# Final group, vector engine: where the per-unit spike comparisons of the last feed-forward group take their input, and the waits around them

A Trainium2 kernel in raw Bass, reviewed for correctness before it was run.

## The reference

~~~python
import numpy as np
import jax
import jax.numpy as jnp
def _softmax(x, axis=-1):
    return jax.nn.softmax(x, axis=axis)
def _gelu(x):
    return jax.nn.gelu(x, approximate=True)
def _silu(x):
    return jax.nn.silu(x)
def _sigmoid(x):
    return jax.nn.sigmoid(x)
def _layernorm(x, axis=-1, eps=1e-05):
    m = jnp.mean(x, axis=axis, keepdims=True)
    v = jnp.var(x, axis=axis, keepdims=True)
    return (x - m) / jnp.sqrt(v + eps)
def _scatter_add(tgt, idx, src, axis=0):
    return tgt.at[idx].add(src)
def _segment_sum(src, seg, n):
    return jax.ops.segment_sum(src, seg, n)
kernel_name = 'mk_flamingo_gated_d1_seqx_r2_d42bd2'
def setup_inputs(seed: int=0):
    np.random.seed(seed)
    _w = jnp.asarray
    def _rec_inputs():
        import jax
        import jax.numpy as jnp
        _rk = jax.random.key(seed)
        x = 0.001912 + 0.9994 * jax.random.normal(jax.random.fold_in(_rk, 1), (8, 224, 512), jnp.float32)
        _lenS = 224 - jax.random.randint(jax.random.fold_in(_rk, 7), (8,), 0, max(1, 224 // 4) + 1, jnp.int32)
        _lenS2 = 750 - jax.random.randint(jax.random.fold_in(_rk, 8), (8,), 0, max(1, 750 // 4) + 1, jnp.int32)
        _ctx_1024P = jax.random.normal(jax.random.fold_in(_rk, 11), (8, 16, 512), jnp.float32)
        _ctx_1024c = jax.random.dirichlet(jax.random.fold_in(_rk, 511), 0.3 * jnp.ones((16,), jnp.float32), (8, 750))
        _ctx_1024t = jnp.einsum('bsk,bkd->bsd', _ctx_1024c, _ctx_1024P)
        _ctx_1024t = _ctx_1024t * jax.lax.rsqrt(jnp.mean(jnp.square(_ctx_1024t)) + 1e-12) * 0.953939
        ctx_1024 = -0.000125008 + 0.999885 * (_ctx_1024t + 0.3 * jax.random.normal(jax.random.fold_in(_rk, 611), (8, 750, 512), jnp.float32))
        _g = jax.random.normal(jax.random.fold_in(_rk, 9001), (2, 1), jnp.float32)
        _g = jnp.sign(_g) * jnp.maximum(jnp.abs(_g), 1.0) + (_g == 0) * 1.0
        g_xattn = _g[0]
        g_ffn = _g[1]
        return (x, ctx_1024, g_xattn, g_ffn)
    x, ctx_1024, g_xattn, g_ffn = _rec_inputs()
    def _L0_xattn_setup():
        import jax, jax.numpy as jnp
        import numpy as np
        D_MODEL = 512
        D_HEAD = 64
        NHEADS = 8
        IN_DIM = D_HEAD * NHEADS
        EPS = 1e-05
        def layernorm(x, g, b):
            mu = jnp.mean(x, axis=-1, keepdims=True)
            var = jnp.var(x, axis=-1, keepdims=True)
            return (x - mu) * jax.lax.rsqrt(var + EPS) * g + b
        key = jax.random.key(seed)
        ks = jax.random.split(key, 8)
        B, M, L = (4, 4096, 64)
        x = jax.random.normal(ks[0], (B, M, D_MODEL), dtype=jnp.float32)
        latents = jax.random.normal(ks[1], (B, L, D_MODEL), dtype=jnp.float32)
        s = 1.0 / np.sqrt(D_MODEL)
        Wq = jax.random.normal(ks[2], (D_MODEL, IN_DIM), dtype=jnp.float32) * s
        Wkv = jax.random.normal(ks[3], (D_MODEL, 2 * IN_DIM), dtype=jnp.float32) * s
        Wout = jax.random.normal(ks[4], (IN_DIM, D_MODEL), dtype=jnp.float32) * (1.0 / np.sqrt(IN_DIM))
        gm = jnp.ones((D_MODEL,), jnp.float32)
        bm = jnp.zeros((D_MODEL,), jnp.float32)
        gl = jnp.ones((D_MODEL,), jnp.float32)
        bl = jnp.zeros((D_MODEL,), jnp.float32)
        return {'x': x, 'latents': latents, 'Wq': Wq, 'Wkv': Wkv, 'Wout': Wout, 'gm': gm, 'bm': bm, 'gl': gl, 'bl': bl}
    _L0_xattn_all = _L0_xattn_setup()
    _L0_xattn_in = {k: v for k, v in _L0_xattn_all.items() if k in ('Wq', 'Wkv', 'Wout', 'gm', 'bm', 'gl', 'bl')}
    del _L0_xattn_all
    def _L0_ffn_setup():
        import jax, jax.numpy as jnp
        import numpy as np
        import math
        BETA = 0.9
        THRESHOLD = 1.0
        NUM_STEPS = 5
        ALPHA = 2.0
        @jax.custom_vjp
        def spike_fn(u):
            return (u > 0).astype(u.dtype)
        def _spike_fwd(u):
            return (spike_fn(u), u)
        def _spike_bwd(u, g):
            s = jnp.pi / 2.0 * ALPHA * u
            return (g * (ALPHA / 2.0) / (1.0 + s * s),)
        spike_fn.defvjp(_spike_fwd, _spike_bwd)
        key = jax.random.key(seed)
        k1, k2, k3 = jax.random.split(key, 3)
        n_embd = 512
        x = jax.random.normal(k1, (4, 1024, n_embd), dtype=jnp.float32)
        W_fc = jax.random.normal(k2, (4 * n_embd, n_embd), dtype=jnp.float32) / math.sqrt(n_embd)
        W_proj = jax.random.normal(k3, (n_embd, 4 * n_embd), dtype=jnp.float32) / math.sqrt(4 * n_embd)
        return {'x': x, 'W_fc': W_fc, 'W_proj': W_proj}
    _L0_ffn_all = _L0_ffn_setup()
    _L0_ffn_in = {k: v for k, v in _L0_ffn_all.items() if k in ('W_fc', 'W_proj')}
    del _L0_ffn_all
    return {'x': x, 'ctx_1024': ctx_1024, 'g_xattn': g_xattn, 'g_ffn': g_ffn, 'L0_xattn_Wq': _L0_xattn_in['Wq'], 'L0_xattn_Wkv': _L0_xattn_in['Wkv'], 'L0_xattn_Wout': _L0_xattn_in['Wout'], 'L0_xattn_gm': _L0_xattn_in['gm'], 'L0_xattn_bm': _L0_xattn_in['bm'], 'L0_xattn_gl': _L0_xattn_in['gl'], 'L0_xattn_bl': _L0_xattn_in['bl'], 'L0_ffn_W_fc': _L0_ffn_in['W_fc'], 'L0_ffn_W_proj': _L0_ffn_in['W_proj']}
def reference(x, ctx_1024, g_xattn, g_ffn, L0_xattn_Wq, L0_xattn_Wkv, L0_xattn_Wout, L0_xattn_gm, L0_xattn_bm, L0_xattn_gl, L0_xattn_bl, L0_ffn_W_fc, L0_ffn_W_proj):
    import jax
    import jax.numpy as jnp
    def _L0_xattn_ref(x, latents, Wq, Wkv, Wout, gm, bm, gl, bl):
        import jax, jax.numpy as jnp
        import numpy as np
        D_MODEL = 512
        D_HEAD = 64
        NHEADS = 8
        IN_DIM = D_HEAD * NHEADS
        EPS = 1e-05
        def layernorm(x, g, b):
            mu = jnp.mean(x, axis=-1, keepdims=True)
            var = jnp.var(x, axis=-1, keepdims=True)
            return (x - mu) * jax.lax.rsqrt(var + EPS) * g + b
        scale = D_HEAD ** (-0.5)
        xn = layernorm(x, gm, bm)
        ln = layernorm(latents, gl, bl)
        q = ln @ Wq
        kv_input = jnp.concatenate([xn, ln], axis=-2)
        kv = kv_input @ Wkv
        k, v = jnp.split(kv, 2, axis=-1)
        def heads(t):
            B, S, _ = t.shape
            return t.reshape(B, S, NHEADS, D_HEAD).transpose(0, 2, 1, 3)
        q, k, v = (heads(q), heads(k), heads(v))
        q = q / scale
        sim = jnp.einsum('bhid,bhjd->bhij', q, k)
        sim = sim - jax.lax.stop_gradient(jnp.max(sim, axis=-1, keepdims=True))
        attn = jax.nn.softmax(sim, axis=-1)
        out = jnp.einsum('bhij,bhjd->bhid', attn, v)
        B, H, L, dh = out.shape
        out = out.transpose(0, 2, 1, 3).reshape(B, L, H * dh)
        return out @ Wout
    def _L0_ffn_ref(x, W_fc, W_proj):
        import jax, jax.numpy as jnp
        import numpy as np
        import math
        BETA = 0.9
        THRESHOLD = 1.0
        NUM_STEPS = 5
        ALPHA = 2.0
        @jax.custom_vjp
        def spike_fn(u):
            return (u > 0).astype(u.dtype)
        def _spike_fwd(u):
            return (spike_fn(u), u)
        def _spike_bwd(u, g):
            s = jnp.pi / 2.0 * ALPHA * u
            return (g * (ALPHA / 2.0) / (1.0 + s * s),)
        spike_fn.defvjp(_spike_fwd, _spike_bwd)
        h = jnp.square(jax.nn.relu(jnp.einsum('bsd,fd->bsf', x, W_fc)))
        y = jnp.einsum('bsf,df->bsd', h, W_proj)
        def step(mem, _):
            reset = jax.lax.stop_gradient(spike_fn(mem - THRESHOLD))
            mem_new = BETA * mem + y - reset * THRESHOLD
            spk = spike_fn(mem_new - THRESHOLD)
            return (mem_new, spk)
        mem0 = jnp.zeros_like(y)
        _, spks = jax.lax.scan(step, mem0, None, length=NUM_STEPS)
        return jnp.sum(spks, axis=0) / NUM_STEPS
    x = x + jnp.tanh(g_xattn[0]) * _L0_xattn_ref(ctx_1024, _layernorm(x, axis=-1), L0_xattn_Wq, L0_xattn_Wkv, L0_xattn_Wout, L0_xattn_gm, L0_xattn_bm, L0_xattn_gl, L0_xattn_bl)
    x = x + jnp.tanh(g_ffn[0]) * _L0_ffn_ref(_layernorm(x, axis=-1), L0_ffn_W_fc, L0_ffn_W_proj)
    return x
_drawn_inputs = setup_inputs
def setup_inputs(seed=0):
    import zlib
    import numpy as np
    out = dict(_drawn_inputs(seed))
    spreads = {'L0_xattn_gm': (1.0, 0.2),
     'L0_xattn_bm': (0.0, 0.1),
     'L0_xattn_gl': (1.0, 0.2),
     'L0_xattn_bl': (0.0, 0.1)}
    factors = {}
    for name, (base, spread) in spreads.items():
        noise = np.random.default_rng([zlib.crc32(name.encode()), seed]).standard_normal(out[name].shape)
        drawn = base * np.exp(spread * noise) if base else spread * noise
        out[name] = jnp.asarray(drawn.astype(out[name].dtype))
    for name, factor in factors.items():
        out[name] = (out[name] * factor).astype(out[name].dtype)
    return out
~~~

## The kernel before

This version passed the check below.

Parts that the change does not touch are left out, as marked.

~~~python
from contextlib import ExitStack
import numpy as np
import concourse.bass as bass
from concourse import mybir
F32 = mybir.dt.float32
F32R = mybir.dt.float32r
BF16 = mybir.dt.bfloat16
ALU = mybir.AluOpType
ACT = mybir.ActivationFunctionType
AX = mybir.AxisListType
P = 128
EPS = 1e-5
LOWEST = -3.0e38
BETA = 0.9
THRESHOLD = 1.0
STEPS = 5
def spike_levels():
    beta, threshold = np.float32(BETA), np.float32(THRESHOLD)
    def spikes(y):
        mem, n = np.float32(0.0), 0
        for _ in range(STEPS):
            reset = threshold if mem > threshold else np.float32(0.0)
# ... lines 23 to 25 left out
    levels = []
    for i in range(1, STEPS + 1):
        lo, hi = 0, int(np.float32(2.0 * THRESHOLD).view(np.uint32))
        while hi - lo > 1:
# ... lines 30 to 36 left out
LEVELS = spike_levels()
def flamingo_block(nc, x, ctx_in, g_xattn, g_ffn, Wq, Wkv, Wout, gm, bm, gl, bl, WfcT, WprojT, out):
    B, L, D = x.shape
    T = ctx_in.shape[1]
    F = WfcT.shape[1]
    DH = 64
    HEADS = D // DH
    DC = D // P
    LT = L // 2
    CTX_TILES = 6
    CT = (T - 4 * P) // 2
    TILES = CTX_TILES + 2
    KEYS = T + L
    HALF = 512
    XO = 2
    XS = 8
    LINE = 16
    PAIRS = HEADS // 2
    SQ = 32
    QB = 2 * L // SQ
    QSCALE = float(DH) ** 0.5
    VOFF = 96
    HP = P // 2
    ROWS = [P] * 4 + [CT] * 2 + [LT] * 2
    AT = [sum(ROWS[:t]) for t in range(TILES)]
    OUT_ROWS = (P, L - P)
    XW = 1024
    STEPS_S = TILES // 2
    COPIES = 2 * STEPS_S
    FOLDS = 2 * (STEPS_S - 1)
    VF = 6
    VL = TILES - VF
    GROUP_AT = [0, 4 * P, KEYS]
    PASSES = ((0, 0), (0, 1), (1, 0))
    TG = 512
    GROUPS = -(-B * L // TG)
    LAST_TG = B * L - (GROUPS - 1) * TG
    FC = F // P
    assert 4 * P + 2 * CT == T and CT <= P and XS + KEYS + XO <= XW and HALF == 4 * P and D == 512
    assert 0 < LAST_TG <= TG // 2 and DC == 4 and LAST_TG % P == 0 and GROUPS == 4
    TOK = [TG, TG, LAST_TG, TG]
    NT = [n // P for n in TOK]
    T0 = [sum(NT[:g]) for g in range(GROUPS + 1)]
    FINAL = GROUPS - 1
    UNITS = [(0, 0, TG, 0), (1, 0, TG, 1), (2, 0, TG, 2), (3, 0, TG // 2, 3), (3, TG // 2, TG // 2, 0)]
    MOMENTS = [11, 11, 8]
    SMALL = TOK.index(LAST_TG)
    x_flat = x.rearrange("b l d -> (b l) d")
    out_flat = out.rearrange("b l d -> (b l) d")
    x1_dram = nc.dram_tensor("x1_scratch", (B * L, D), F32, kind="Internal").ap()
    keep = ExitStack()
    with keep:
        def sb(stack, name, shape, dt=F32):
            return stack.enter_context(nc.sbuf_tensor(name, shape, dt))
        def sem(name):
            return keep.enter_context(nc.semaphore(name))
# ... lines 93 to 111 left out
        score = keep.enter_context(nc.psum_tensor("score", [P, 4, 512], F32))
        work = [keep.enter_context(nc.psum_tensor(f"work{i}", [P, 512], F32)) for i in range(2)]
        maxes = keep.enter_context(nc.psum_tensor("maxes", [P, 512], F32))
        heads_out = keep.enter_context(nc.psum_tensor("heads_out", [P, 512], F32))
# ... lines 116 to 151 left out
        UPS = 6
        LAG = 2
        SLOTS = 8
        PIECES = [("up", j) for j in range(UPS)] + [("down", j) for j in range(UPS - LAG)]
# ... lines 156 to 158 left out
        AHEAD = 2 * UPS + 2
# ... lines 160 to 162 left out
        EARLY = 4
# ... lines 164 to 172 left out
        def z_bank(g, i):
            return score[:, i, :] if g == 0 else (work[0], work[1], maxes, heads_out)[i][:, :]
        def spike_bank(n):
            return (maxes, heads_out)[n % 2][:, 0:D // 2].bitcast(BF16)
# ... lines 177 to 179 left out
        def h_part(g, j, part):
            return wf[:, part, j, :] if g == FINAL else hT[:, j % 3, part, 0:TOK[g]]
        FIRST = [(0, 0), (1, 0), (0, 1), (1, 1), (0, 2), (1, 2), (2, 0), (2, 1)]
        FIRST_FREE = {(0, 2): 2, (1, 2): 3, (2, 1): 5}
        FIRST_SHIFTS = [(0, 0), (1, 0), (0, 2), (1, 2), (2, 0)]
        LATE_SHIFTS = [(2, 2), (3, 0), (3, 2)]
# ... lines 186 to 197 left out
        def tile_bank(t):
            return score[:, t % 4, :]
        def up_bank(j):
            return work[j % 2]
# ... lines 202 to 292 left out
        down_mm = sem("down_mm")
        y_mm = sem("y_mm")
        y_done = sem("y_done")
        lif = sem("lif")
        spk_done = sem("spk_done")
        step_spk = sem("step_spk")
        spkT_mm = sem("spkT_mm")
        fin_done = sem("fin_done")
# ... lines 301 to 306 left out
        EVEN = 112
        def first_tiles(lo, hi):
            return ctx_in[0, AT[lo]:AT[hi], :].rearrange("(t r) d -> r t d", r=ROWS[lo])
        LN_ACT = (0, 2, 5, 7)
        LN_POOL = (1, 3, 4, 6)
        bm_columns = gain[:, 1, :].rearrange("p (k o) -> p k o", o=1).to_broadcast([P, DC, P - LT])
        end_columns = gain[:, 1::2, :].rearrange("p v k -> p k v")
        ENDS = (slice(XS - XO, XS), slice(XS + KEYS, XS + KEYS + XO))
        NA = B
        staged = [vals[:, (i % 2) * DC:(i % 2 + 1) * DC, :] for i in range(4)]
        LIF_OPS = 2 * (STEPS - 1)
        def step_spikes(u):
            n = UNITS[u][2]
            place = ysmall[:, :] if u % 2 == 0 else h32[:, :, :].rearrange("p a t -> p (a t)")
            return place[:, 0:2 * n].bitcast(BF16).rearrange("p (k t) -> p k t", k=4)
        @block.sync
        def _(sp):
# ... lines 324 to 383 left out
            def store_units():
                cut = (DC - 1) * P
                rows = group_rows(out_flat, FINAL)
                sp.wait_ge(fin_done, T0[FINAL] + DC - 1)
                for i in range(2):
                    two = slice(2 * i, 2 * i + 2)
                    sp.dma_start(rows[:, two, 0:cut], fin[:, two, 0:cut]).then_inc(fin_out, 16)
                for i, part in enumerate((slice(0, 2), slice(2, 3), slice(3, 4))):
                    sp.wait_ge(fin_done, T0[FINAL] + DC + i)
                    sp.dma_start(rows[:, part, cut:D], fin[:, part, cut:D]).then_inc(fin_out, 16)
            def load_piece(n):
# ... lines 395 to 415 left out
            for g in range(1, GROUPS):
                if g < FINAL:
                    sp.wait_ge(zt_mm, T0[g + 1])
                    load_z(g + 1)
# ... lines 420 to 425 left out
        def _(pe):
# ... lines 427 to 434 left out
            def transposes(b, g, first=False):
                pe.wait_ge(ln_done, (b - 1) * TILES + 4 * (g + 1))
                for k in range(DC):
# ... lines 438 to 441 left out
                    for t in range(4 * g, 4 * g + 4):
                        at = AT[t] - GROUP_AT[g]
                        mm = pe.transpose(score[:, k, at:at + ROWS[t]], xin[0:ROWS[t], t, k * P:(k + 1) * P],
                                          ident[0:ROWS[t], 0:ROWS[t]])
                    mm.then_inc(tr_done, 1)
# ... lines 447 to 485 left out
            def scores(b, p, half, first=False, last=False):
# ... lines 487 to 489 left out
                for k in (2 * half, 2 * half + 1):
# ... lines 491 to 500 left out
                    for t in (2 * k, 2 * k + 1):
                        for n_, (i, j) in enumerate(PASSES):
                            for e in range(2):
                                rows = slice(e * DH, (e + 1) * DH)
                                mm = pe.matmul(score[0:ROWS[t], 2 * (k % 2) + e, t % 2 * L:(t % 2 + 1) * L],
                                               kst[rows, s, i, AT[t]:AT[t] + ROWS[t]], qst[rows, s, j, :],
                                               start=(n_ == 0), stop=(n_ == 2))
# ... lines 508 to 528 left out
            def totals(b, p, bank=heads_out):
# ... lines 530 to 536 left out
                mm.then_inc(pv_done, 1)
            def out_projection(b, *parts, bank=work, behind=None):
                for i in parts:
                    if i == 0:
                        pe.wait_ge(o_done, b * PAIRS + PAIRS)
                    if behind is not None:
                        done, n = behind
                        pe.wait_ge(done, n + i)
# ... lines 545 to 571 left out
            def down(g, j, ds=range(DC)):
# ... lines 573 to 577 left out
                for d in ds:
                    for m, (w, a_) in enumerate(PASSES):
                        mm = pe.matmul(score[:, d, 0:n], wp[:, w, j, d * P:(d + 1) * P], h_part(g, j, a_)[:, 0:n],
                                       start=(j == 0 and m == 0), stop=(j == FC - 1 and m == 2))
                    if j == FC - 1:
                        mm.then_inc(y_mm, 1)
                    elif d == DC - 1:
                        mm.then_inc(down_mm, 1)
# ... lines 586 to 698 left out
            def first_transposes(*ts):
                for t in ts:
# ... lines 701 to 706 left out
                    for k in range(DC):
                        if g == 1 and t == 4:
                            pe.wait_ge(xlo_done, k + 1)
                        mm = pe.transpose(score[:, k, at:at + ROWS[t]], xin[0:ROWS[t], t, k * P:(k + 1) * P],
                                          ident[0:ROWS[t], 0:ROWS[t]])
                        if t == 4 * g + 3:
# ... lines 713 to 801 left out
            def last_down(at, n, bank, backs):
                if bank == 0:
                    pe.wait_ge(y_done, FINAL * DC + 1)
                d = DC - 1
                for j in range(FC):
                    for m, (w, a_) in enumerate(PASSES):
                        mm = pe.matmul(score[:, bank, 0:n], wp[:, w, j, d * P:(d + 1) * P],
                                       h_part(FINAL, j, a_)[:, at:at + n],
                                       start=(j == 0 and m == 0), stop=(j == FC - 1 and m == 2))
                    if j == FC - 1:
                        mm.then_inc(y_mm, 1)
                    for u, after in backs:
                        if j == after:
                            unit_back(u)
            def spikes_back(g, *tiles):
                n = TOK[g]
                pe.wait_ge(spk_done, g * 2 + 2)
                if g == FINAL - 1:
                    pe.wait_ge(z_lo, T0[GROUPS])
                for i in tiles:
# ... lines 822 to 828 left out
            def unit_back(u):
                d, at, n, _ = UNITS[u]
                pe.wait_ge(spk_done, FINAL * 2 + (u + 1))
                pe.wait_ge(fin_done, T0[FINAL] + u - 1)
                last = spikes[:, d * TG + at:d * TG + at + n]
                bank = spike_bank(T0[FINAL] + u) if u == 0 else (maxes, heads_out)[(T0[FINAL] + u) % 2]
                if u > 0:
                    pe.wait_ge(step_spk, 4 * u)
                for i in range(n // P):
                    tile = slice(i * P, (i + 1) * P)
                    if u == 0:
                        mm = pe.transpose(bank[:, tile], last[:, tile], ident_b[:, :])
                    else:
                        for k in range(5):
                            mm = pe.matmul(bank[:, tile], step_spikes(u)[:, k, tile] if k < 4 else last[:, tile],
                                           ident_b[:, :], start=(k == 0), stop=(k == 4))
                mm.then_inc(spkT_mm, 1)
            def last_back():
                u = DC
                d, at, n, _ = UNITS[u]
                last = spikes[:, d * TG + at:d * TG + at + n]
                pe.wait_ge(fin_done, T0[FINAL] + u - 1)
                for k in range(5):
                    if k < 4:
                        pe.wait_ge(step_spk, 4 * (u - 1) + k + 1)
                    else:
                        pe.wait_ge(spk_done, FINAL * 2 + (u + 1))
                    for i, bank in enumerate(last_banks):
                        tile = slice(i * P, (i + 1) * P)
                        mm = pe.matmul(bank[:, 0:P], step_spikes(u)[:, k, tile] if k < 4 else last[:, tile],
                                       ident_b[:, :], start=(k == 0), stop=(k == 4))
                        if k == 4:
# ... lines 861 to 922 left out
        def _(act):
            def copy_scores(b, p, *steps, first=False):
# ... lines 925 to 927 left out
                for k in steps:
                    act.wait_ge(s_mm, (b * PAIRS + p) * STEPS_S + (k + 1))
                    r = ROWS[2 * k]
                    for e in range(2):
                        act.activation(probs[0:r, (2 * p + e) % 4, 2 * k * L:(2 * k + 2) * L],
                                       score[0:r, 2 * (k % 2) + e, 0:2 * L], ACT.Copy).then_inc(s_copied, 1)
            def exponentials(b, h):
                act.wait_ge(sub_done, b * HEADS + (h + 1))
# ... lines 936 to 984 left out
            def hi_chunks(b, g, *ks):
                for k in ks:
# ... lines 987 to 990 left out
                    if g == 0:
                        act.activation(xT[:, 0, k, XS:XS + HALF], score[:, k, 0:HALF], ACT.Copy,
                                       scale=gain[:, 0, k:k + 1]).then_inc(xhi_done, 1)
                    else:
                        act.activation(xT[:, 0, k, XS + HALF:XS + T], score[:, k, 0:2 * CT], ACT.Copy,
                                       scale=gain[:, 0, k:k + 1])
                        act.activation(xT[:, 0, k, XS + T:XS + KEYS], score[:, k, 2 * CT:2 * CT + L], ACT.Copy,
                                       scale=gain[:, 2, k:k + 1]).then_inc(xhi_done, 1)
            def heads_hi(b, p):
# ... lines 1000 to 1031 left out
            def squares(g, j):
# ... lines 1033 to 1035 left out
                act.activation(h32[:, j % 2, 0:n], relu[:, j % 2, 0:n], ACT.Square).then_inc(h_done, 1)
                if g < FINAL and j < 3:
                    act.wait_ge(y_mm, g * DC)
                elif g < FINAL:
                    act.wait_ge(down_mm, g * (FC - 1) + (j - 2))
                act.activation(h_part(g, j, 0), relu[:, j % 2, 0:n], ACT.Square).then_inc(h_hi, 1)
# ... lines 1042 to 1241 left out
            def take_y(g):
# ... lines 1243 to 1246 left out
                for d in range(DC):
                    act.wait_ge(y_mm, g * DC + (d + 1))
                    act.activation(y_at(g)[:, d * n:(d + 1) * n], score[:, d, 0:n], ACT.Copy).then_inc(y_done, 1)
            def group(g):
                for j in range(UPS if g == 0 else 0, FC):
# ... lines 1252 to 1263 left out
            def final_group():
                for j in range(FC):
                    relus(FINAL, j)
                    squares(FINAL, j)
                act.wait_ge(spk_done, FINAL * 2)
                for u, (d, at, n, bank) in enumerate(UNITS):
                    y = neuron[:, d * TG + at:d * TG + at + n]
                    act.wait_ge(y_mm, FINAL * DC + (u + 1))
                    act.activation(y, score[:, bank, 0:n], ACT.Copy).then_inc(y_done, 1)
            for g in range(FINAL):
                group(g)
            final_group()
        @block.vector
        def _(dve):
            def folds(b, p, *steps):
                n = (b * PAIRS + p) * FOLDS
                for k in steps:
                    dve.wait_ge(s_copied, (b * PAIRS + p) * COPIES + (2 * k + 2))
                    r = ROWS[2 * k]
                    for e in range(2):
                        other = probs[0:r, (2 * p + e) % 4, 0:2 * L] if k == 1 else top[0:r, e, :]
                        if k > 1:
                            dve.wait_ge(top_done, n + (2 * k - 3 + e))
                        dve.tensor_tensor(top[0:r, e, :], score[0:r, 2 * (k % 2) + e, 0:2 * L], other,
                                          ALU.max).then_inc(top_done, 1)
            def maxima(b, p):
# ... lines 1290 to 1372 left out
            def first_statistics(i):
# ... lines 1374 to 1384 left out
                dve.wait_ge(mv_done, ts[-1] + 1)
                dve.tensor_scalar(nmu[:, two], mv[:, two, 0], -1.0, None, ALU.mult)
                if i < 3:
                    dve.tensor_scalar(ve[:, two], mv[:, two, 1], EPS, None, ALU.add).then_inc(first_ve, 1)
                else:
                    dve.tensor_scalar(ve[:, two], mv[:, two, 1], 1.0 + EPS, EPS * EPS, ALU.mult,
                                      ALU.add).then_inc(first_ve, 1)
            def lo_chunks(b, g):
                for k in range(DC):
# ... lines 1394 to 1396 left out
                    for lo, hi, v in parts:
                        ins = dve.scalar_tensor_tensor(xT[:, 1, k, XS + lo:XS + hi], score[:, k, lo - at:hi - at],
                                                       gain[:, v, k:k + 1],
                                                       xT[:, 0, k, XS + lo:XS + hi].bitcast(F32),
# ... lines 1401 to 1483 left out
            def first_turn(b):
                maxima(b, 1)
                statistics(b + 1, 0)
                query_maxima(b, 1)
                kq_lo_parts(b, 2, 2)
                statistics(b + 1, 1)
                latent_values(b, 6)
                subtract(b, 2)
                latent_values(b, 7)
                subtract(b, 3)
                normalise(b, 0)
                folds(b, 2, 1)
                heads_lo(b, 0)
                kq_lo_parts(b, 3, 0)
                folds(b, 2, 2, 3)
                maxima(b, 2)
                kq_lo_parts(b, 3, 1)
                lo_chunks(b + 1, 0)
                query_maxima(b, 2)
                kq_lo_parts(b, 3, 2)
                lo_chunks(b + 1, 1)
                subtract(b, 4)
                kq_lo_parts(b + 1, 0, 0)
                folds(b, 3, 1)
                subtract(b, 5)
                kq_lo_parts(b + 1, 0, 1)
                normalise(b, 1)
            def turn(b):
                maxima(b, 1)
                query_maxima(b, 1)
                kq_lo_parts(b, 2, 2)
                latent_values(b, 6)
                subtract(b, 2)
                latent_values(b, 7)
                subtract(b, 3)
                normalise(b, 0)
                folds(b, 2, 1)
                kq_lo_parts(b, 3, 0)
                folds(b, 2, 2, 3)
                kq_lo_parts(b, 3, 1)
                kq_lo_parts(b, 3, 2)
                lo_chunks(b + 1, 0)
                maxima(b, 2)
                gated_residual(b - 1, 0)
                query_maxima(b, 2)
                lo_chunks(b + 1, 1)
                gated_residual(b - 1, 1)
                heads_lo(b, 0)
                subtract(b, 4)
                kq_lo_parts(b + 1, 0, 0)
                subtract(b, 5)
                normalise(b, 1)
                folds(b, 3, 1)
                kq_lo_parts(b + 1, 0, 1)
            def batch(b, first=False, ahead=True):
                if first:
                    first_turn(b)
                else:
                    turn(b)
                folds(b, 3, 2)
                kq_lo_parts(b + 1, 0, 2)
                folds(b, 3, 3)
                maxima(b, 3)
                kq_lo_parts(b + 1, 1, 0)
                heads_lo(b, 1)
                query_maxima(b, 3)
                kq_lo_parts(b + 1, 1, 1, 2)
                subtract(b, 6)
                subtract(b, 7)
                folds(b + 1, 0, 1)
                normalise(b, 2)
                if ahead:
                    statistics(b + 2, 0)
                folds(b + 1, 0, 2)
                kq_lo_parts(b + 1, 2, 0)
                heads_lo(b, 2)
                kq_lo_parts(b + 1, 2, 1)
                folds(b + 1, 0, 3)
                maxima(b + 1, 0)
                if ahead:
                    statistics(b + 2, 1)
                query_maxima(b + 1, 0)
                normalise(b, 3)
                subtract(b + 1, 0)
                folds(b + 1, 1, 1)
                heads_lo(b, 3)
                subtract(b + 1, 1)
                folds(b + 1, 1, 2, 3)
            def split_lo(i, w, *ks):
                for k in ks:
                    dve.wait_ge(w_hi, i * DC + (k + 1))
                    dve.scalar_tensor_tensor(w[:, 1, k, :], staged[i][:, k, :], QSCALE if i == 1 else 1.0,
                                             w[:, 0, k, :].bitcast(F32), ALU.mult, ALU.subtract).then_inc(w_lo[i], 1)
            dve.memset(ones[:, :], 1.0).then_inc(const_ready, 1)
            dve.memset(halfneg[:, :], -0.5).then_inc(const_ready, 1)
            dve.memset(mv[:, :, :], 1.0).then_inc(const_ready, 1)
            dve.memset(qmax[:, :], 0.0)
            dve.memset(eps[:, 0:1], EPS)
            dve.memset(eps[:, 1:2], EPS * EPS).then_inc(const_ready, 1)
            dve.wait_ge(const_ready, 4)
            for i in range(2):
                dve.tensor_copy(tick[:, 1 + i:2 + i], halfneg[:, 0:1]).then_inc(x1_done[i], 1)
            first_statistics(0)
            first_statistics(1)
            split_lo(0, wk, 0, 1)
            dve.wait_ge(gain_ready, 1)
            for i, end in enumerate(ENDS):
                dve.wait_ge(ends_hi, i + 1)
                dve.tensor_tensor(xT[:, 1, :, end], end_columns, xT[:, 0, :, end].bitcast(F32), ALU.subtract)
            dve.tensor_tensor(dshift[:, :], gain[:, 3, :], gain[:, 1, :], ALU.subtract).then_inc(dshift_done, 1)
            first_statistics(2)
            first_statistics(3)
            lo_chunks(0, 0)
            split_lo(1, wq, 0, 1, 2)
            lo_chunks(0, 1)
            kq_lo_parts(0, 0, 0, first=True)
            split_lo(1, wq, 3)
            kq_lo_parts(0, 1, 0, first=True)
            dve.wait_ge(shift_hi, 2)
            dve.tensor_tensor(offsets[:, 1, :, LT:P], bm_columns, offsets[:, 0, :, LT:P].bitcast(F32), ALU.subtract)
            dve.wait_ge(dshift_done, 1)
            dve.tensor_tensor(offsets[:, 1, :, 0:LT], dshift[:, :].rearrange("p (k o) -> p k o", o=1)
                              .to_broadcast([P, DC, LT]), offsets[:, 0, :, 0:LT].bitcast(F32),
                              ALU.subtract).then_inc(dshift_done, 1)
            kq_lo_parts(0, 0, 1, first=True)
            kq_lo_parts(0, 1, 1, first=True)
            kq_lo_parts(0, 0, 2, first=True)
            kq_lo_parts(0, 1, 2, first=True)
            folds(0, 0, 1)
            folds(0, 0, 2, 3)
            kq_lo_parts(0, 2, 0, first=True)
            maxima(0, 0)
            kq_lo_parts(0, 2, 1, first=True)
            query_maxima(0, 0)
            subtract(0, 0)
            folds(0, 1, 1)
            subtract(0, 1)
            dve.wait_ge(gate_half, 1)
            dve.tensor_scalar(gate[:, 1:2], gate[:, 1:2], 1.0 / STEPS, None, ALU.mult).then_inc(gate_ready, 1)
            folds(0, 1, 2, 3)
            dve.wait_ge(gate_ready, 1)
            dve.wait_ge(v_row, 1)
            dve.wait_ge(v_shift, 1)
            batch(0, first=True)
            with dve.Fori(1, NA - 2) as b:
                batch(b)
            batch(NA - 2, ahead=False)
            last_batch(NA - 1)
            def neuron_step(g, u, k):
                if g < FINAL:
                    n = DC * TOK[g] // 2
                    at = u * n
                else:
                    d, off, n, _ = UNITS[u]
                    at = d * TG + off
                y = y_at(g)[:, at:at + n]
                s = spikes[:, at:at + n]
                if u == 0 and k == 0:
                    dve.wait_ge(spkT_mm, T0[g])
                if k == 0:
                    dve.wait_ge(y_done, g * DC + ((u + 1) * (DC // 2) if g < FINAL else u + 1))
                dve.wait_ge(lif, g * LIF_OPS + (STEPS - 1) * u + k)
                if u > 0 and k == 0:
                    dve.wait_ge(spk_done, g * 2 + u)
                if k == 0:
                    ins = dve.tensor_scalar(s, y, LEVELS[0], None, ALU.is_gt)
                else:
                    ins = dve.scalar_tensor_tensor(s, y, LEVELS[k], s, ALU.is_gt, ALU.add)
                ins.then_inc(spk_done if k == STEPS - 1 else lif, 1)
            def unit_steps(u):
                d, off, n, _ = UNITS[u]
                at = d * TG + off
                y = neuron[:, at:at + n]
                dve.wait_ge(y_done, FINAL * DC + (u + 1))
                for k in range(STEPS - 1):
                    dve.tensor_scalar(step_spikes(u)[:, k, :], y, LEVELS[k], None, ALU.is_gt).then_inc(step_spk, 1)
                dve.tensor_scalar(spikes[:, at:at + n], y, LEVELS[STEPS - 1], None, ALU.is_gt).then_inc(spk_done, 1)
            def neuron_steps(g, lo, hi):
                for n in range(lo, hi):
                    neuron_step(g, n // STEPS, n % STEPS)
            def finish(g, *tiles):
                dve.wait_ge(fin_in, g * 16 + 16)
                for i in tiles:
                    dve.wait_ge(spkT_mm, T0[g] + (i + 1))
                    dve.scalar_tensor_tensor(fin[:, i, :], spike_bank(T0[g] + i), gate[:, 1:2], fin[:, i, :], ALU.mult,
                                             ALU.add).then_inc(fin_done, 1)
            def finish_last():
                for i, bank in enumerate(last_banks):
                    dve.wait_ge(spkT_mm, T0[FINAL] + DC + 1 + i)
                    f = fin[:, NT[FINAL] - 2 + i, (DC - 1) * P:D]
                    dve.scalar_tensor_tensor(f, bank[:, 0:P], gate[:, 1:2], f, ALU.mult, ALU.add).then_inc(fin_done, 1)
            def finish_unit(u):
                d, at, n, _ = UNITS[u]
                dve.wait_ge(fin_in, FINAL * 16 + 16)
                dve.wait_ge(spkT_mm, T0[FINAL] + (u + 1))
                f = fin[:, at // P:(at + n) // P, d * P:(d + 1) * P]
                bank = spike_bank(T0[FINAL] + u) if u == 0 else (maxes, heads_out)[(T0[FINAL] + u) % 2]
                dve.scalar_tensor_tensor(f, bank[:, 0:n].rearrange("p (i r) -> p i r", r=P),
                                         gate[:, 1:2], f, ALU.mult, ALU.add).then_inc(fin_done, 1)
            def first_group():
                for j in range(UPS, FC):
                    h_lo_part(0, j)
                    split_weights(*with_neurons(j))
                    if j == MOMENTS[0]:
                        group_moments(1)
                group_lo(1, *range(NT[1]))
            def second_group():
                for j in range(FC):
                    h_lo_part(1, j)
                    if j < 12:
                        neuron_steps(0, 10 * j // 12, 10 * (j + 1) // 12)
                    if j == MOMENTS[1]:
                        group_moments(2)
                    if j == 13:
                        finish(0, 0, 1)
                    if j == 14:
                        finish(0, 2, 3)
                group_lo(2, *range(NT[2]))
            def third_group():
                for j in range(FC):
                    h_lo_part(2, j)
                    if j < 10:
                        neuron_steps(1, j, j + 1)
                    if j == MOMENTS[2]:
                        group_moments(3)
                group_lo(3, *range(NT[3]))
            def final_group():
                for j in range(FC):
                    h_lo_part(3, j)
                    if j in (1, 4):
                        finish(1, *((0, 1) if j == 1 else (2, 3)))
                    if 4 <= j < 14:
                        neuron_steps(2, j - 4, j - 3)
                    if j == 14:
                        finish(2, 0, 1)
                neuron_steps(3, 0, STEPS)
                unit_steps(1)
                finish_unit(0)
                unit_steps(2)
                finish_unit(1)
                unit_steps(3)
                finish_unit(2)
                finish_unit(3)
                unit_steps(4)
                finish_last()
            first_group()
            second_group()
            third_group()
            final_group()
        @block.gpsimd
        def _(pool):
            def denominators(b, p):
                at = 2 * p % 4
                total = dsum[:, at:at + 2, :]
                tile = lambda t: probs[0:ROWS[t], at:at + 2, t * L:(t + 1) * L]
                n = (b * PAIRS + p) * (TILES - 2)
                pool.wait_ge(exp_done, b * HEADS + (2 * p + 2))
                pool.tensor_tensor(total, tile(0), tile(1), ALU.add).then_inc(dchain, 1)
                for t in range(2, TILES):
                    pool.wait_ge(dchain, n + (t - 1))
                    pool.tensor_tensor(total[0:ROWS[t]], total[0:ROWS[t]], tile(t),
                                       ALU.add).then_inc(dchain if t < TILES - 1 else dsum_done, 1)
            def inverse_root(ready, n, done, lo, hi):
                pool.wait_ge(ready, n)
                pool.tensor_tensor(rstd[:, lo:hi], ve[:, lo:hi], halfneg[:, lo:hi], ALU.pow).then_inc(done, 1)
            def layer_norm_root(b, g):
                inverse_root(ve_done, (b - 1) * 2 + (g + 1), root_done, 4 * g, 4 * g + 4)
                pool.wait_ge(root_done, (b - 1) * 2 + (g + 1))
                pool.tensor_tensor(nmr[:, 4 * g:4 * g + 4], nmu[:, 4 * g:4 * g + 4], rstd[:, 4 * g:4 * g + 4],
                                   ALU.mult).then_inc(rstd_done, 1)
            def group_root(g):
                inverse_root(g_ve, g + 1, g_root, 0, 4)
                pool.wait_ge(g_root, g + 1)
                pool.tensor_tensor(nmr[:, 0:4], nmu[:, 0:4], rstd[:, 0:4], ALU.mult).then_inc(g_rstd, 1)
            def batch(b, last, first=False):
                if not last and not first:
                    layer_norm_root(b + 1, 0)
                    layer_norm_root(b + 1, 1)
                denominators(b, 0)
                if first:
                    layer_norm_root(b + 1, 0)
                    layer_norm_root(b + 1, 1)
                if last:
                    group_root(0)
                denominators(b, 1)
                if last:
                    for n in range(EARLY):
                        pool.wait_ge(fw_hi, n + 1)
                        pool.tensor_tensor(piece(n, 1), stage(n), piece(n, 0).bitcast(F32),
                                           ALU.subtract).then_inc(fw_lo_early, 1)
                denominators(b, 2)
                if not last:
                    denominators(b, 3)
            pool.memset(ident[:, :], 0.0).then_inc(ident_ready, 1)
            pool.memset(ident_b[:, :], 0.0).then_inc(ident_ready, 1)
            pool.wait_ge(ident_ready, 2)
            for m in (ident, ident_b):
                pool.affine_select(out=m[:, :], in_=m[:, :], compare_op=ALU.not_equal, fill=1.0, base=0,
                                   pattern=[[-1, P]], channel_multiplier=1).then_inc(ident_ready, 1)
            pool.wait_ge(ident_ready, 4)
            pool.memset(probs[CT // 32 * 32:P, :, 4 * L:CTX_TILES * L], LOWEST).then_inc(pad_ready, 1)
            pool.wait_ge(pad_ready, 1)
            pool.memset(probs[64:P, :, CTX_TILES * L:], LOWEST).then_inc(pad_ready, 1)
            pool.wait_ge(pad_ready, 2)
            pool.wait_ge(const_ready, 4)
            def first_root_of(i):
                two = slice(2 * i, 2 * i + 2)
                inverse_root(first_ve, i + 1, first_root, 2 * i, 2 * i + 2)
                pool.wait_ge(first_root, i + 1)
                pool.tensor_tensor(nmr[:, two], nmu[:, two], rstd[:, two], ALU.mult).then_inc(first_rstd, 1)
            def first_norm(t):
                r = ROWS[t]
                pool.wait_ge(first_rstd, t // 2 + 1)
                pool.tensor_scalar(xin[0:r, t, :], xin[0:r, t, :], rstd[0:r, t:t + 1], nmr[0:r, t:t + 1],
                                   ALU.mult, ALU.add).then_inc(ln_pool, 1)
            def split_lo(i, w, *ks):
                for k in ks:
                    pool.wait_ge(w_hi, i * DC + (k + 1))
                    pool.tensor_tensor(w[:, 1, k, :], staged[i][:, k, :], w[:, 0, k, :].bitcast(F32),
                                       ALU.subtract).then_inc(w_lo[i], 1)
            first_root_of(0)
            first_norm(1)
            first_root_of(1)
            first_norm(3)
            split_lo(0, wk, 2, 3)
            first_root_of(2)
            first_root_of(3)
            first_norm(4)
            first_norm(6)
            split_lo(2, wv, 0, 1, 2, 3)
            split_lo(3, wo, 0, 1, 2, 3)
            batch(0, False, first=True)
            with pool.Fori(1, NA - 1) as b:
                batch(b, False)
            batch(NA - 1, True)
            for g in range(1, GROUPS):
                group_root(g)
_ORDER = ["x", "ctx_1024", "g_xattn", "g_ffn", "L0_xattn_Wq", "L0_xattn_Wkv", "L0_xattn_Wout", "L0_xattn_gm",
          "L0_xattn_bm", "L0_xattn_gl", "L0_xattn_bl", "L0_ffn_W_fc", "L0_ffn_W_proj"]
def kernel(**inputs):
    import numpy as np
    import concourse.bacc as bacc
    from concourse import mybir as mb
    from concourse.bass_utils import run_bass_kernel_spmd
    def laid_out(name):
# ... lines 1829 to 1836 left out
    for name in _ORDER:
        a = laid_out(name)
        arrays[f"in_{name}"] = a
        args.append(nc.dram_tensor(f"in_{name}", a.shape, mb.dt.from_np(a.dtype), kind="ExternalInput").ap())
    shape = np.asarray(inputs["x"]).shape
    args.append(nc.dram_tensor("out", shape, mb.dt.float32, kind="ExternalOutput").ap())
# ... lines 1843 to 1846 left out
~~~

## The change

In the last group each unit's feed-forward result is copied from PSUM to SBUF by the scalar engine, and the vector engine then makes five threshold comparisons on the copy. The change lets the first comparison of units 1 to 4 read the accumulated result straight from its `score` bank as soon as the matmuls have finished. The scalar engine's copy then runs beside the first comparison instead of ahead of it. The other four comparisons still read the SBUF copy, and the semaphore counts stay the same, so the tail should get shorter by roughly one copy per unit.

~~~diff
--- before.py
+++ after.py
@@ -1650,13 +1650,16 @@
                 else:
                     ins = dve.scalar_tensor_tensor(s, y, LEVELS[k], s, ALU.is_gt, ALU.add)
                 ins.then_inc(spk_done if k == STEPS - 1 else lif, 1)
             def unit_steps(u):
-                d, off, n, _ = UNITS[u]
+                d, off, n, bank = UNITS[u]
                 at = d * TG + off
                 y = neuron[:, at:at + n]
+                dve.wait_ge(y_mm, FINAL * DC + (u + 1))
+                dve.tensor_scalar(step_spikes(u)[:, 0, :], score[:, bank, 0:n], LEVELS[0], None,
+                                  ALU.is_gt).then_inc(step_spk, 1)
                 dve.wait_ge(y_done, FINAL * DC + (u + 1))
-                for k in range(STEPS - 1):
+                for k in range(1, STEPS - 1):
                     dve.tensor_scalar(step_spikes(u)[:, k, :], y, LEVELS[k], None, ALU.is_gt).then_inc(step_spk, 1)
                 dve.tensor_scalar(spikes[:, at:at + n], y, LEVELS[STEPS - 1], None, ALU.is_gt).then_inc(spk_done, 1)
             def neuron_steps(g, lo, hi):
                 for n in range(lo, hi):
~~~

## The check

The check is the build for the chip, then a run in the instruction-level simulator with its race detector on. The run must end, and the outputs must be finite and agree with the reference within bounds. The ways it can end:

A. it passes
B. a data race: two accesses to the same memory (SBUF, PSUM or DRAM) that nothing orders, a PSUM bank conflict among them
C. a semaphore race: a wait that different increments can meet, or an increment or clear that is not ordered with a wait and can change what the wait sees
D. deadlock or hang: instructions wait on each other for ever, whether the build finds the cycle, the simulator stops, or the run times out
E. NaN or inf turns up in an output or on the way
F. wrong values: finite, but they differ from the reference by more than the check allows
G. a read of memory that was never written or still holds another tile's data, or an access out of bounds
H. the build refuses the kernel: no space, an operand or instruction that the hardware rules do not allow, or a check of the builder such as low-precision accumulation
I. the chip stops the program with an error

## The review, before the run

**PSUM bank `score[:, bank, :]`, units 1 to 4 (highest risk).** Three engines meet here.
- PE writes the bank and raises `y_mm`.
- ACT waits `act.wait_ge(y_mm, FINAL * DC + (u + 1))` and runs `act.activation(y, score[:, bank, 0:n], ACT.Copy)`.
- DVE now waits `dve.wait_ge(y_mm, FINAL * DC + (u + 1))` and reads `score[:, bank, 0:n]` too.

Both readers wait on the same count of the same semaphore. Both take all 128 partitions and the same columns of the same bank. The wait that used to order DVE after ACT, `dve.wait_ge(y_done, FINAL * DC + (u + 1))`, now stands after the new read. ACT waits for nothing from DVE in this loop beyond `spk_done >= FINAL * 2`, which dates from group 2. No chain of semaphores orders the pair in either direction.

Two reads do not conflict as data, but the Trainium skill's page "PSUM — Partial Sum Buffer" counts a ScalarE read against a VectorE read of one bank and quadrant as a collision. It reports the error raised on every execute and wrong data returned to the readers.

The overlap is real where DVE is already waiting. By the skill's VectorE page, 512 columns from PSUM cost about (172+512)/1.2 = 570 ns on ACT and (120+512)/0.96 = 658 ns on DVE. A unit of 512 columns needs 48 matmuls. If DVE is idle at `y_mm`, both reads start together and overlap almost entirely.

The unchanged code keeps such pairs apart. `folds` waits `s_copied ... + (2 * k + 2)`, which is ACT's copy of the very step it reads. Step k=2 needs only `top` and the finished matmul as data. `lo_chunks` takes the `xT` high part that ACT writes in `hi_chunks`, so it follows that read by data. Nothing visible relies on concurrent ACT and DVE reads of one bank.

**PE overwriting a bank under the new read: safe in the visible code.** Unit 4 reuses bank 0 after `pe.wait_ge(y_done, FINAL * DC + 1)`. Unit 0 still goes through `neuron_step` and does not read PSUM from DVE. Banks 1 to 3 are not rewritten by later units. `last_banks` is not shown, but `last_back` waits for `fin_done >= T0[FINAL] + 3`. That comes from `finish_unit(2)`, behind `unit_steps(3)` in DVE order.

**`step_spikes` storage: safe.**
- Units 1 and 3 use `h32`, and units 2 and 4 use `ysmall`.
- Before unit 3 writes, `finish_unit(1)` has waited for PE's unit-1 matmuls through `spkT_mm`. `finish_unit(2)` does the same for unit 4.
- The earlier readers of `h32` (`h_lo_part(3, j)`) and of group 2's y (`neuron_steps(2, ...)`) are on DVE, and PE has waited for them through `h_lo` and `spk_done` before it raises the `y_mm` that `unit_steps` waits for.
- Four slices of 512 bf16 fill the 1024 fp32 words of `h32`.

**Semaphores: safe.** `step_spk` still gets four increments per unit from DVE alone: one new, then `range(1, STEPS - 1)` gives three. PE waits `4 * u` in `unit_back` and `4 * (u - 1) + k + 1` in `last_back`, and both match, with slice 0 still first. `y_mm` and `spk_done` gain no increment.

**Deadlock: none found.** `y_mm` must already arrive before ACT can raise `y_done`, so the new wait adds no cycle.

**Numerics: safe.** The ACT Copy moves fp32 to the array that the old comparison read. Comparing the bank with `LEVELS[0]` should give the same 0 or 1 in bf16.

**Operands: legal.** There is one PSUM tensor input, an immediate, an SBUF output, and at most 512 columns within one bank.

**Least trust:** the `tensor_scalar` on `score[:, bank, 0:n]` before the `y_done` wait. Passing would require that the detector ignore two reads of one PSUM bank by different engines.

A 0.20, B 0.74, C 0.01, D 0.01, E 0.005, F 0.015, G 0.005, H 0.01, I 0.005

Forecast: B

## The result

The version failed with a data race.

~~~text
PsumBankConflict: PSUM bank conflict (core 0): Activation READ(score) and the earlier DVE READ(score) both use PSUM bank 1, partitions 0-31, and nothing orders them: the earlier instruction is DVE instruction #1130 and engine Activation is only synchronized with DVE instructions through #1124. Two engines may not access one 2048-byte PSUM bank within the same 32-partition quadrant at the same time, reads included and whether or not their bytes overlap (here partitions 0-127 on DVE and 0-127 on Activation): the bank is one single-ported RAM per partition and the hardware does not arbitrate. On trn2 the NEFF runs to completion and NRT reports TRAINIUM_NC_ERROR_TYPE_PSUM_COLLISION (NRT_EXEC_COMPLETED_WITH_ERR, code 1004), a colliding read can return corrupted data and a colliding Activation or DVE write is mostly dropped; measured for every pairing of a PE write, an Activation read or write and a DVE read or write in one block, clean across quadrants and across banks. Order the two with a semaphore wait, or put them on different banks. (neuron-cc's scheduler fences such pairs, in a pass concourse does not run; Tile serializes the accesses to each PSUM bank.)
Prior Instruction I-7599 : DVE TensorScalarPtr wait:S[y_mm]>=14 out=[dt.bfloat16@h32_set:[[2048, 128], [1, 512]]] in=[dt.float32@score_set+512:[[2048, 128], [1, 512]], 0.24419429898262024] op0=AluOpType.is_gt reverse0=False op1=AluOpType.bypass reverse1=False apply_transpose=False is_tensor_scalar_addr=False is_scalar_tensor_tensor=False is_tensor_tensor_scan=False negate_second_output=False  update:S[step_spk]++1
Current Instruction I-6046 : ACT Activation wait:S[y_mm]>=14 out=[dt.float32@neuron_set+512:[[4096, 128], [1, 512]]] in=[dt.float32@score_set+512:[[2048, 128], [1, 512]], 0, 1, 0] func=ActivationFunctionType.Copy  update:S[y_done]++1
~~~

## The repair

A later version passed the same check. Against the failing version:

~~~diff
--- before.py
+++ after.py
@@ -289,18 +289,19 @@
         relu_done = sem("relu_done")
         h_done = sem("h_done")
         h_hi = sem("h_hi")
         h_lo = sem("h_lo")
         down_mm = sem("down_mm")
         y_mm = sem("y_mm")
         y_done = sem("y_done")
         lif = sem("lif")
         spk_done = sem("spk_done")
+        over = sem("over")
         step_spk = sem("step_spk")
         spkT_mm = sem("spkT_mm")
         fin_done = sem("fin_done")
         fin_out = sem("fin_out")
         block = keep.enter_context(nc.Block())
         def tile_src(b, t):
             if t < CTX_TILES:
                 return ctx_in[b, AT[t]:AT[t] + ROWS[t], :]
             return x[b, (t - CTX_TILES) * LT:(t - CTX_TILES + 1) * LT, :]
@@ -1264,18 +1265,23 @@
             def final_group():
                 for j in range(FC):
                     relus(FINAL, j)
                     squares(FINAL, j)
                 act.wait_ge(spk_done, FINAL * 2)
                 for u, (d, at, n, bank) in enumerate(UNITS):
                     y = neuron[:, d * TG + at:d * TG + at + n]
                     act.wait_ge(y_mm, FINAL * DC + (u + 1))
                     act.activation(y, score[:, bank, 0:n], ACT.Copy).then_inc(y_done, 1)
+                act.wait_ge(y_done, FINAL * DC + len(UNITS))
+                act.activation(relu[:, 0, 0:n], y, ACT.Relu, bias=eps[:, 2:3]).then_inc(over, 1)
+                act.wait_ge(over, 1)
+                act.wait_ge(spk_done, FINAL * 2 + len(UNITS) - 1)
+                act.activation(spikes[:, d * TG + at:d * TG + at + n], relu[:, 0, 0:n], ACT.Sign).then_inc(spk_done, 1)
             for g in range(FINAL):
                 group(g)
             final_group()
         @block.vector
         def _(dve):
             def folds(b, p, *steps):
                 n = (b * PAIRS + p) * FOLDS
                 for k in steps:
                     dve.wait_ge(s_copied, (b * PAIRS + p) * COPIES + (2 * k + 2))
@@ -1573,18 +1579,19 @@
                 for k in ks:
                     dve.wait_ge(w_hi, i * DC + (k + 1))
                     dve.scalar_tensor_tensor(w[:, 1, k, :], staged[i][:, k, :], QSCALE if i == 1 else 1.0,
                                              w[:, 0, k, :].bitcast(F32), ALU.mult, ALU.subtract).then_inc(w_lo[i], 1)
             dve.memset(ones[:, :], 1.0).then_inc(const_ready, 1)
             dve.memset(halfneg[:, :], -0.5).then_inc(const_ready, 1)
             dve.memset(mv[:, :, :], 1.0).then_inc(const_ready, 1)
             dve.memset(qmax[:, :], 0.0)
             dve.memset(eps[:, 0:1], EPS)
+            dve.memset(eps[:, 2:3], -LEVELS[STEPS - 1])
             dve.memset(eps[:, 1:2], EPS * EPS).then_inc(const_ready, 1)
             dve.wait_ge(const_ready, 4)
             for i in range(2):
                 dve.tensor_copy(tick[:, 1 + i:2 + i], halfneg[:, 0:1]).then_inc(x1_done[i], 1)
             first_statistics(0)
             first_statistics(1)
             split_lo(0, wk, 0, 1)
             dve.wait_ge(gain_ready, 1)
             for i, end in enumerate(ENDS):
@@ -1645,28 +1652,26 @@
                 dve.wait_ge(lif, g * LIF_OPS + (STEPS - 1) * u + k)
                 if u > 0 and k == 0:
                     dve.wait_ge(spk_done, g * 2 + u)
                 if k == 0:
                     ins = dve.tensor_scalar(s, y, LEVELS[0], None, ALU.is_gt)
                 else:
                     ins = dve.scalar_tensor_tensor(s, y, LEVELS[k], s, ALU.is_gt, ALU.add)
                 ins.then_inc(spk_done if k == STEPS - 1 else lif, 1)
             def unit_steps(u):
-                d, off, n, bank = UNITS[u]
+                d, off, n, _ = UNITS[u]
                 at = d * TG + off
                 y = neuron[:, at:at + n]
-                dve.wait_ge(y_mm, FINAL * DC + (u + 1))
-                dve.tensor_scalar(step_spikes(u)[:, 0, :], score[:, bank, 0:n], LEVELS[0], None,
-                                  ALU.is_gt).then_inc(step_spk, 1)
                 dve.wait_ge(y_done, FINAL * DC + (u + 1))
-                for k in range(1, STEPS - 1):
+                for k in range(STEPS - 1):
                     dve.tensor_scalar(step_spikes(u)[:, k, :], y, LEVELS[k], None, ALU.is_gt).then_inc(step_spk, 1)
-                dve.tensor_scalar(spikes[:, at:at + n], y, LEVELS[STEPS - 1], None, ALU.is_gt).then_inc(spk_done, 1)
+                if u < len(UNITS) - 1:
+                    dve.tensor_scalar(spikes[:, at:at + n], y, LEVELS[STEPS - 1], None, ALU.is_gt).then_inc(spk_done, 1)
             def neuron_steps(g, lo, hi):
                 for n in range(lo, hi):
                     neuron_step(g, n // STEPS, n % STEPS)
             def finish(g, *tiles):
                 dve.wait_ge(fin_in, g * 16 + 16)
                 for i in tiles:
                     dve.wait_ge(spkT_mm, T0[g] + (i + 1))
                     dve.scalar_tensor_tensor(fin[:, i, :], spike_bank(T0[g] + i), gate[:, 1:2], fin[:, i, :], ALU.mult,
                                              ALU.add).then_inc(fin_done, 1)
~~~

## Which parts matter

Each of these was run through the same check:

- only the part of the repair at lines 298 to 298 (from `step_spk = sem("step_spk")`) of the failing version: failed with a data race, as before
- only the part of the repair at lines 1582 to 1582 (from `dve.memset(eps[:, 1:2], EPS * EPS).then_inc(const_ready, 1)`) of the failing version: failed with a data race, as before
- only the part of the repair at lines 1654 to 1663 (from `d, off, n, bank = UNITS[u]`) of the failing version: deadlocked ("DeadlockException: Deadlock detected! / simulate(): machine quiescent with 11 timeline(s) still parked — deadlock: /   core 0 I-279: parked on SemWait { wait: SyncWait { sync_type: semaphore, id: 225, ant_name: Some("fin_done"), wait_mode: sem_ge_imm, wait_value: Some(15), wait_reg: None }, receive_overhead_ns: 0 }")
- the repair without its part at lines 1273 to 1273 (from `for g in range(FINAL):`) of the failing version: deadlocked ("DeadlockException: Deadlock detected! / simulate(): machine quiescent with 11 timeline(s) still parked — deadlock: /   core 0 I-279: parked on SemWait { wait: SyncWait { sync_type: semaphore, id: 226, ant_name: Some("fin_done"), wait_mode: sem_ge_imm, wait_value: Some(15), wait_reg: None }, receive_overhead_ns: 0 }")
- the repair without its part at lines 1582 to 1582 (from `dve.memset(eps[:, 1:2], EPS * EPS).then_inc(const_ready, 1)`) of the failing version: read memory that it had not written, or went out of bounds ("RuntimeError: Attempt to read data for sbuf tensor eps (id: 18) accessed memory that's uninitialized")
- the repair without its part at lines 1654 to 1663 (from `d, off, n, bank = UNITS[u]`) of the failing version: failed with a data race, as before

## Why

**The fault.** `unit_steps` now waits `dve.wait_ge(y_mm, FINAL * DC + (u + 1))` and at once compares `score[:, bank, 0:n]` with `LEVELS[0]`. ACT's `final_group` waits on the same count of the same semaphore and reads the same slice with `act.activation(y, score[:, bank, 0:n], ACT.Copy)`. The wait that used to put DVE behind ACT, `dve.wait_ge(y_done, FINAL * DC + (u + 1))`, now comes after the new read. PE's increment releases both readers, and neither waits for the other before it reads.

**The message, counted out.** FINAL is 3 and DC is 4, so `S[y_mm]>=14` means u = 1. `UNITS[1]` is `(1, 0, TG, 1)`: bank 1 and 512 columns, which matches `score_set+512` and PSUM bank 1. ACT writes at `d * TG + at` = 512, matching `neuron_set+512`. DVE writes to `h32`, the `step_spikes` place for odd u. Both take partitions 0-127. The order known to ACT ends at DVE instruction #1124, and the read is #1130. Both accesses are reads, so neither changes the bytes that the other takes; the conflict is over the bank, which by the message is one single-ported RAM per partition, and a colliding read can return corrupted data.

**What the repair does.** The cure is in the hunk at lines 1654 to 1663. It deletes the `y_mm` wait and the comparison from `score`, and restores `for k in range(STEPS - 1)` on `y` behind `y_done`. DVE no longer touches these banks in `unit_steps`, so the conflict is gone and not merely hidden. The repair without this hunk raced as before.

The same hunk also adds `if u < len(UNITS) - 1`, which takes the last comparison of unit 4 away from DVE. That is a separate change, and the rest of the repair exists to serve it:
- ACT makes that comparison with Relu (bias `-LEVELS[STEPS - 1]`) and Sign, and raises `spk_done`.
- `over` orders Relu before Sign.
- `eps[:, 2:3]` holds the bias.

**The runs of parts agree.** The `over` line alone and the `eps` line alone still raced. The repair without the `eps` line read an unwritten `eps`.

With only the `unit_steps` hunk, or without the ACT lines, the program deadlocked. The chain, in code order:
- DVE's `unit_steps(4)` skips its `spk_done` increment, so `spk_done` stops at 6 + 4 = 10.
- PE's `last_back` then waits at k = 4 for `FINAL * 2 + (u + 1)` = 11.
- DVE's `finish_last`, which follows `unit_steps(4)`, waits for `spkT_mm` from that PE step.
- SP's `store_units` waits for `fin_done` at 10 + 4 + 1 = 15, which `finish_last` would raise. Of the waits printed, this one fits the parked value.

So that deadlock comes from half of the second change, not from the race.

A repair without the second change is the `unit_steps` hunk without the `if` guard. That is the kernel before the change, which passed. Moving the `y_done` wait above the PSUM comparison would also order the two reads, but would give up the overlap (not run).

**Not settled.** Only unit 1 was reported. Units 2 to 4 run the same lines, and the printed code shows the same missing order, but no run shows them separately. The deadlock message prints neither the engine of I-279 nor the other parked timelines.

## On a chip

It can do harm on a chip whenever the two reads overlap in time: the Trainium skill's page "PSUM — Partial Sum Buffer" measured a ScalarE read against a VectorE read of one bank and quadrant, with the collision error (status 1004) on every execute of a test whose two access streams overlapped, and mostly wrong data for the readers. The tool message also names code 1004 and says that a colliding read can return corrupted data. Whether the two overlap in this kernel on silicon depends on timing, and no chip run is shown.

## The review in hindsight

The review named the fault, the lines and the letter. The deciding step was to put both waits side by side: "Both readers wait on the same count of the same semaphore." It then saw that the `y_done` wait "now stands after the new read", and did not accept two reads as harmless, because a PSUM bank is guarded by bank and quadrant and not by bytes.

Comparing the new code with `folds` and `lo_chunks`, which both follow ACT's read, showed that the change departs from an order kept elsewhere.

One sentence speaks of direct waits only: "ACT waits for nothing from DVE in this loop beyond `spk_done >= FINAL * 2`". `y_mm` comes from PE, which may itself have waited for DVE, so order can also arrive through PE. The conclusion stands, since nothing PE waits for before unit 1's `y_mm` can follow the new DVE read, and the tool shows ACT's knowledge ending at #1124, before #1130.

## What to carry to other kernels

When a change lets a second engine read a PSUM bank earlier, look for a semaphore that orders it against every other engine on that bank and quadrant, readers included. Two engines released by the same count of one semaphore are not ordered with each other by that wait. A wait for another engine's copy may be all that keeps two readers apart, so moving it below a new read removes that protection even when every count still adds up. When a repair also moves an increment to another engine, take both halves together: here the half that drops the increment deadlocked without the half that adds it.
